# A change to a kernel

A Trainium2 kernel in raw Bass. Each change is traced through the code before it is run; then its result is given, and at the end why.

## The inputs

From the reference program:

~~~python
kernel_name = 'mk_seq_preln_d1_jaxref_r4_4ca510'
~~~

The reference program's inputs, by name, type and shape:

~~~text
L0_attn_hidden_states: float32 [2, 2048, 256]
L0_attn_w_qkv: float32 [768, 256]
L0_attn_b_qkv: float32 [768]
L0_ffn_ln1_w: float32 [256]
L0_ffn_ln1_b: float32 [256]
L0_ffn_ln2_w: float32 [256]
L0_ffn_ln2_b: float32 [256]
L0_ffn_conv_w: float32 [256, 1, 3]
L0_ffn_attn_w: float32 [256, 768]
L0_ffn_proj_w: float32 [256, 256]
L0_ffn_router_w: float32 [256, 4]
L0_ffn_expert_wv: float32 [4, 256, 2048]
L0_ffn_expert_proj: float32 [4, 1024, 256]
~~~

## The kernel

This version passes the check below. Parts that the changes do not touch are left out, as marked.

~~~python
import concourse.bass as bass
from concourse import mybir
from contextlib import ExitStack
FP32 = mybir.dt.float32
BF16 = mybir.dt.bfloat16
FP32R = mybir.dt.float32r
ALU = mybir.AluOpType
ACT = mybir.ActivationFunctionType
AX = mybir.AxisListType
B = 2
T = 2048
C = 256
P = 128
NT = T // P
CH = C // P
H = 16
D = C // H
HG = 4
NG = H // HG
QC = 512
NC = T // QC
TC = QC // P
VW = D + 1
# ... lines 24 to 27 left out
F = 4 * C
NE = B * NT + E4 - 1
# ... lines 30 to 34 left out
N = B * NT
class Phase:
    def __init__(self, nc, ctx, tag):
        self.nc, self.ctx, self.tag = nc, ctx, tag
    def sb(self, name, shape, dt):
        return self.ctx.enter_context(self.nc.sbuf_tensor(name + self.tag, shape, dt))
    def right(self, name, shape, dt):
        return self.ctx.enter_context(self.nc.sbuf_tensor(name + self.tag, shape, dt, side="right"))
    def sem(self, name):
        return self.ctx.enter_context(self.nc.semaphore(name + self.tag))
class Norm:
# ... lines 46 to 60 left out
    def add_rows(self, dve, X, n):
        return dve.bn_stats(self.st[:, n, :], X[:, n, :])
    def sum_up(self, dve, b, last):
# ... lines 64 to 71 left out
        dve.tensor_scalar(self.ve[:, 1, t], self.mv[:, t, 1], 1.0 + EPS, EPS * EPS, ALU.mult, ALU.add).then_inc(self.var_ready, 1)
# ... lines 73 to 90 left out
def local_phase(nc, PS, V, X, norm, later, src, w_dram, bias_c, bias_v, even_odd, identf, x_out):
    ctx = ExitStack()
    with ctx:
        ph = Phase(nc, ctx, "A")
        sb, sem = ph.sb, ph.sem
        G = N // TC
        R = 4
        NB = QC // HD
        W = sb("W", [P, CH, 3 * C], FP32)
        IDF = norm.IDF
# ... lines 101 to 115 left out
        mx = sb("mx", [P, R * NB], FP32)
        sm = sb("sm", [P, R * NB, HD], FP32)
        pr = sb("pr", [P, 2, R, 2, 2 * CH, P // HD, HD], FP32)
        yT = sb("yT", [P, HG, D, P], FP32)
        rd = sb("rd", [P, 2, TC, HG], FP32)
        yo = sb("yo", [P, 4, HG, TC, D], FP32)
        pT = PS[:, 0, 0:C].rearrange("p (c t) -> p c t", c=CH)
        pQ = PS[:, 1, :]
        pV = PS[:, 2, 0:C]
        pO = PS[:, 3, :]
        pY = [PS[:, i, :] for i in (2, 0)]
        pS = PS[:, 4:8, :]
        S3 = pS.rearrange("p r (n k) -> p (r n) k", k=HD)
        consts = sem("consts")
# ... lines 130 to 152 left out
        NU = HG * D // TC
        WEIGH = {(k, i): [TC * (k - 1) + i] for k in range(1, G + 1) for i in range(TC)}
        WEIGH.update({(NC + 1, i): [] for i in (0, 1)})
        WEIGH.update({(NC + 1, 2 + u): [TC * NC + 2 * u, TC * NC + 2 * u + 1] for u in (0, 1)})
        TURNS = {(NC + 1, 0): range(0, NU // 2), (NC + 1, 1): range(NU // 2, NU), (G, TC - 1): range(NU, 2 * NU)}
        block = ctx.enter_context(nc.Block())
        @block.sync
        def _(sp):
            for k in range(G):
                b, c = divmod(k, NC)
                sp.dma_start(X[:, TC * k:TC * (k + 1), :], src(b)[:, TC * c:TC * (c + 1), :]).then_inc(rows[k], 16)
            for dst, s in later:
                sp.dma_start(dst, s).then_inc(norm.loaded, 16)
            for k in range(G):
                b, c = divmod(k, NC)
                sp.wait_ge(x_ready, D // TC * (k + 1))
                sp.dma_start(x_out(b)[:, TC * c:TC * (c + 1), :], X[:, TC * k:TC * (k + 1), :]).then_inc(norm.x_stored, 16)
        @block.gpsimd
        def _(pool):
            pool.memset(V[:, :, :, D:VW], 1.0).then_inc(ones, 1)
            pool.memset(ZB[:, :], 0.0).then_inc(ones, 1)
            pool.memset(pr[:, :, :, :, :, :, :], 0.0).then_inc(ones, 1)
            for u in range(B * NU):
                g, q = divmod(u, D // TC)
                x = X[:, HG * g:HG * (g + 1), TC * D * q:TC * D * (q + 1)].rearrange("p j (s d) -> p j s d", d=D)
# ... lines 178 to 180 left out
        def _(act):
            act.dma_start(IDF[:, :], identf).then_inc(consts, 16)
            act.dma_start(W[:, :, :], w_dram).then_inc(consts, 16)
            act.dma_start(BC[:, :, :], bias_c).then_inc(consts, 16)
            act.dma_start(BV[:, :], bias_v).then_inc(consts, 16)
            act.dma_start(EO[:, :], even_odd).then_inc(consts, 16)
# ... lines 187 to 190 left out
            def rows_out(n):
                k, i = divmod(n, TC)
# ... lines 193 to 197 left out
            def heads_out(k, u):
                a, f = divmod(u, CH)
# ... lines 200 to 212 left out
            def values_out(n):
# ... lines 214 to 217 left out
                act.activation(yT[:, :, :, P // D * i:P // D * (i + 1)].rearrange("p g s a -> p g a s"),
                               pO.rearrange("p (g a s) -> p g a s", g=HG, s=D), ACT.Copy).then_inc(yt_ready, 1)
            act.wait_ge(consts, N_CONST)
# ... lines 221 to 236 left out
            norm.root(act, 0)
        @block.vector
        def _(dve):
# ... lines 240 to 244 left out
            def variances(k):
                dve.wait_ge(rows[k], 16)
                t = slice(TC * k, TC * (k + 1))
                for n in range(TC * k, TC * (k + 1)):
                    last = dve.bn_stats(st[:, n, :], X[:, n, :])
# ... lines 250 to 254 left out
            def inverses(k):
# ... lines 256 to 258 left out
            def normalise(n):
                if n >= 4:
                    dve.wait_ge(tp_done, n - 3)
                dve.tensor_scalar(hn[:, n % 4, :], X[:, n, :], mv[:, n, 0:1], rs[:, n:n + 1],
                                  ALU.subtract, ALU.mult).then_inc(hn_ready, 1)
            def values(n):
                dve.wait_ge(v_done, n + 1)
                dve.tensor_tensor(V[:, n, :, 0:D], pV.rearrange("p (h d) -> p h d", h=H),
                                  BV[:, :].rearrange("p (h d) -> p h d", h=H), ALU.add).then_inc(v_ready, 1)
            def subtract(k):
# ... lines 269 to 271 left out
                link(dve.reduce_max(mx[:, :], S3, AX.X))
                dve.tensor_tensor(sm[:, :, :], S3, mx[:, :].unsqueeze(2).broadcast_to([P, R * NB, HD]), ALU.subtract)\
# ... lines 274 to 285 left out
            def results(u):
                dve.wait_ge(y_done, u + 1)
                o = pY[u % 2].rearrange("p (s j w) -> p s j w", s=TC, j=HG)
# ... lines 289 to 291 left out
                dve.tensor_tensor(yo[:, u % 4, :, :, :].rearrange("p j s d -> p s j d"), o[:, :, :, 0:D],
                                  rd[:, u % 2, :, :].unsqueeze(3).broadcast_to([P, TC, HG, D]), ALU.mult).then_inc(y_ready, 1)
            dve.wait_ge(consts, N_CONST)
            dve.tensor_scalar(BQ[:, :], BC[:, 0, :], D ** -0.5, None, ALU.mult).then_inc(bias_ready, 1)
            dve.tensor_tensor(BK[:, :, :], BC[:, 1, :].unsqueeze(2).broadcast_to([P, CH, 2]),
                              EO[:, :].unsqueeze(1).broadcast_to([P, CH, 2]), ALU.mult).then_inc(bias_ready, 1)
            dve.wait_ge(ones, 3)
            variances(0)
            inverses(0)
# ... lines 301 to 303 left out
            for k in range(-2, G + 1):
                for i in range(TC):
                    n = TC * (k + 2) + i + 2
                    if n < N:
                        if n % TC == 0:
                            inverses(n // TC)
# ... lines 310 to 318 left out
                    if k == G and i == 0:
                        dve.wait_ge(x_ready, NU)
                        for m in range(NT):
                            last = norm.add_rows(dve, X, m)
                        norm.sum_up(dve, 0, last)
# ... lines 324 to 328 left out
        def _(pe):
# ... lines 330 to 339 left out
            def heads(k, u):
                a, f = divmod(u, CH)
# ... lines 342 to 349 left out
            def values(n):
                k, i = divmod(n, TC)
# ... lines 352 to 358 left out
            def scores(k):
# ... lines 360 to 373 left out
            def weigh(n):
                k, i = divmod(n, TC)
# ... lines 376 to 381 left out
                for f in range(CH):
                    for r in range(R):
                        for e in range(2):
                            h = 2 * R * f + 2 * r + e
                            g, j = divmod(h, HG)
                            last = pe.matmul(pO[HD * j:HD * j + VW, g * P:(g + 1) * P], V[:, n, h, :],
                                             pr[:, i // 2, r, i % 2, 2 * f + e, :, :].rearrange("p j q -> p (j q)"), start=True, stop=True)
                last.then_inc(pv_done, 1)
            def turn_back(u, v_begun, t_begun):
                b, v = divmod(u, NU)
                g, q = divmod(v, D // TC)
# ... lines 393 to 399 left out
                for s in range(TC):
                    last = pe.transpose(pY[u % 2][:, s * P:(s + 1) * P], yT[:, g, TC * q + s, :], IDF[:, :])
                last.then_inc(y_done, 1)
            pe.wait_ge(consts, N_CONST)
            pe.wait_ge(ones, 3)
            pe.matmul(pO, ZB[:, 0:P], ZB[:, :], start=True, stop=True)
            for k in range(-2, G + 1):
                if 0 <= k < G:
                    scores(k)
# ... lines 409 to 418 left out
def project_phase(nc, PS, V, X, norm, con, pt, stacks):
    ctx = ExitStack()
    with ctx:
        ph = Phase(nc, ctx, "PB")
        sb, sem = ph.sb, ph.sem
        W, RC, RS, LW, LB, CW = con.W, con.RC, con.RS, con.LW, con.LB, con.CW
        IDF, mv, rs = norm.IDF, norm.mv, norm.rs
        hT = sb("hT", [P, CH, B, T + 2], FP32)
# ... lines 427 to 433 left out
        pT = [PS[:, i, 0:CH * P].rearrange("p (c t) -> p c t", c=CH) for i in (0, 1)]
        pQ = [PS[:, i, :] for i in (2, 3)]
        pV = [PS[:, i, 0:C] for i in (4, 5)]
        pP = [PS[:, i, :].rearrange("p (n t) -> p n t", n=4) for i in (6, 7)]
# ... lines 438 to 458 left out
        def _(sp):
            for k in range(N // TC):
                b, c = divmod(k, NC)
                sp.wait_ge(pbd_ready, TC * (k + 1))
                sp.wait_ge(pba_ready, TC * (k + 1))
                sp.dma_start(pt[b].rearrange("n p t -> p n t")[:, :, c * QC:(c + 1) * QC], PB[:, k % 2, :, :].bitcast(FP32))\
                  .then_inc(pt_stored[k % 2], 16)
                if 0 < k <= NC:
                    sp.wait_ge(pt_stored[(k - 1) % 2], 16 * ((k - 1) // 2 + 1))
                    for dst, rows in stacks(k - 1):
                        sp.dma_start(dst, rows).then_inc(norm.stk_loaded[0], 16)
            for i in range(2):
                sp.wait_ge(pt_stored[i], 16 * (N // TC // 2))
            sp.wait_ge(norm.x_stored, 16 * B * NC)
        @block.gpsimd
        def _(pool):
# ... lines 475 to 484 left out
        def _(act):
            def normalise(n):
# ... lines 487 to 490 left out
                act.activation(hn[:, n % 4, :], X[:, n, :], ACT.Identity, scale=rs[:, 1, n:n + 1], bias=shift[:, n:n + 1]).then_inc(hn_ready, 1)
            def evacuate(n):
                b, i = divmod(n, NT)
# ... lines 494 to 499 left out
            def values(n):
                act.wait_ge(qkv_done, n + 1)
                act.activation(V[:, n, :, 0:D], pV[n % 2].rearrange("p (h d) -> p h d", h=H), ACT.Copy).then_inc(v_ready, 1)
            def parts_out(n):
                k, i = divmod(n, TC)
# ... lines 505 to 508 left out
            act.wait_ge(norm.loaded, con.N_CONST)
# ... lines 510 to 512 left out
            for s in range(N + LP + 1):
# ... lines 514 to 521 left out
                if s == ROOTS:
                    norm.root(act, 1)
        @block.vector
        def _(dve):
# ... lines 526 to 530 left out
            def shifts(b):
                t = slice(NT * b, NT * (b + 1))
                link(norm.invert(dve, b))
                dve.scalar_tensor_tensor(out=shift[:, t], in0=mv[:, t, 0], scalar=-1.0, in1=rs[:, 1, t], op0=ALU.mult, op1=ALU.mult)\
                   .then_inc(shift_ready, 1)
            def convolve(k):
                b, q = divmod(k, NC)
# ... lines 538 to 540 left out
                for tap in range(3):
                    for c in range(CH):
                        dst = hc[:, k % 2, c, :]
                        past = hT[:, c, b, q * QC + tap:(q + 1) * QC + tap]
                        if tap == 0:
                            last = dve.tensor_scalar(dst, past, CW[:, c, 0:1], None, ALU.mult)
                        else:
                            last = dve.scalar_tensor_tensor(out=dst, in0=past, scalar=CW[:, c, tap:tap + 1], in1=dst,
                                                            op0=ALU.mult, op1=ALU.add)
# ... lines 550 to 552 left out
            def rotate(n):
# ... lines 554 to 562 left out
                for lo in (0, half):
                    hi = half - lo
                    dve.tensor_tensor(rb4[:, :, :, lo:lo + half], s4[:, :, :, hi:hi + half],
                                      RS[:, i, :, lo:lo + half].unsqueeze(2).broadcast_to([P, 2, H, half]), ALU.mult)
                dve.tensor_tensor(ra4, s4, RC[:, i, :, :].unsqueeze(2).broadcast_to([P, 2, H, D]), ALU.mult)\
                   .then_inc(ro_ready, 1)
            def parts_out(n):
                k, i = divmod(n, TC)
# ... lines 571 to 576 left out
            dve.wait_ge(norm.loaded, con.N_CONST)
            dve.wait_ge(zeroed, 1)
            shifts(0)
            for s in range(-AHEAD, N + LP):
                if 0 <= s < SUMS:
                    for m in (2 * s, 2 * s + 1):
                        last = norm.add_rows(dve, X, NT + m)
                if s == SUMS - 1:
                    norm.sum_up(dve, 1, last)
                if s == INVERSES:
                    shifts(1)
                    link(dve.tensor_tensor(norm.nb[:, :], mv[:, :, 0], rs[:, 0, :], ALU.mult))
                    link(dve.tensor_scalar(norm.nb[:, :], norm.nb[:, :], -1.0, None, ALU.mult))
# ... lines 590 to 596 left out
        def _(pe):
# ... lines 598 to 604 left out
            def project(n):
                k, i = divmod(n, TC)
# ... lines 607 to 624 left out
            pe.wait_ge(norm.loaded, con.N_CONST)
# ... lines 626 to 633 left out
def stack_loads(pt, stk, g, c):
    b, hg = divmod(g, NG)
    half, r0 = divmod(hg * HG * D, P)
    t = slice(c * QC, (c + 1) * QC)
    loads = []
    for n in range(len(PARTS_Q)):
        for a in range(2):
            part = (PARTS_Q, PARTS_K)[a][n]
            rows = pt[b, 4 * part + 2 * a + half, r0:r0 + HG * D, t].rearrange("(j x d) t -> x d j t", x=2, d=D)
            for x in range(2):
                r = R_BASE[x] + n * D
                loads.append((stk[:, :, :, :].bitcast(FP32)[r:r + D, a, :, t], rows[x]))
    return loads
class Results:
    def __init__(self, nc, ctx, V, dram, inverses):
        ph = Phase(nc, ctx, "Y")
        self.N = B * NG * NC
        self.CHUNKS = [2, 0, 3, 1]
        self.dram = dram
        self.inverses = inverses
# ... lines 654 to 656 left out
        self.YT = [V[:, NT * b:NT * (b + 1), :, :].rearrange("p n h w -> p (n h w)")[:, 0:CH * T].rearrange("p (c t) -> p c t", c=CH)
                   for b in range(B)]
# ... lines 659 to 665 left out
        self.loaded = [[ph.sem(f"loaded{b}{c}") for c in range(NC)] for b in range(B)]
    def collect(self, sp, n):
        sp.wait_ge(self.ready, n + 1)
        sp.wait_ge(self.den_free, max(1, n))
        for j in range(HG):
# ... lines 671 to 674 left out
    def put_inverses(self, sp, n):
        sp.wait_ge(self.inverted, n + 1)
        sp.dma_start(self.inverses[n % 2].rearrange("j (p t) -> (j p) t", p=HD), self.SUM[:, n % 2, :]).then_inc(self.inverses_put, 16)
    def spread(self, sp, n):
        sp.wait_ge(self.inverses_put, 16 * (n + 1))
        for j in range(HG):
            sp.dma_start(self.DEN[HD * j:HD * j + D, n % 2, :],
                         self.inverses[n % 2, j:j + 1, :].broadcast_to([D, QC])).then_inc(self.den_put[n % 2], 16)
    def scale(self, pool, n):
        pool.wait_ge(self.den_put[n % 2], 64 * (n // 2 + 1))
        pool.tensor_tensor(self.OT[:, n % 2, :], self.OT[:, n % 2, :], self.DEN[:, n % 2, :], ALU.mult).then_inc(self.den_free, 1)
    def store(self, sp, n):
        g, q = divmod(n, NC)
        b, hg = divmod(g, NG)
        c = self.CHUNKS[q]
        half, r0 = divmod(hg * HG * D, P)
        sp.wait_ge(self.den_free, n + 2)
        for j in range(HG):
            sp.dma_start(self.dram[b, half, r0 + D * j:r0 + D * (j + 1), c * QC:(c + 1) * QC],
                         self.OT[HD * j:HD * j + D, n % 2, :]).then_inc(self.stored[n % 2], 16)
    def wait_stored(self, sp, n):
        for i in range(2):
            sp.wait_ge(self.stored[i], 64 * ((n - i + 1) // 2))
# ... lines 698 to 704 stand in the diff
        sb, sem = ph.sb, ph.sem
        GG = B * NG
        E = HG
        LEAD = 21
        PVLAG = 2
        STACKS = 16
        NPAR = 2
        PAST = 9
        CHUNKS = [2, 0, 3, 1]
# ... lines 714 to 721 left out
        STEPS = [(c, kt, max(0, kt - TC * c) * P) for c in CHUNKS
                 for kt in spread(range(TC * c), range(TC * c, TC * (c + 1)), of_steps)]
        PAIRS = [(c, i, k, p) for c in CHUNKS
                 for i, k in spread([(i, k) for i in range(TC) for k in range(c)], [(i, c) for i in reversed(range(TC))], of_pairs)
                 for p in range(HG // 2)]
        NS = len(STEPS)
        assert len(PAIRS) == 2 * NS
        BEGIN = [min(s for s in range(NS) if STEPS[s][0] == c) for c in CHUNKS]
        LAST = [max(s for s in range(NS) if STEPS[s][0] == c) for c in CHUNKS]
        TAKEN = [max(n for n in range(2 * NS) if PAIRS[n][0] == c) // 2 - LEAD for c in CHUNKS]
        MROW = {t + 2: q for q, t in enumerate(TAKEN)}
        RESULT = {s + PVLAG + 2: q for q, s in enumerate(LAST)}
# ... lines 734 to 747 stand in the diff
        def masked(kind, g, m):
            return kind == "scores" and PAIRS[m][0] == PAIRS[m][2]
# ... lines 750 to 776 stand in the diff
        consts = sem("consts")
        masks = sem("masks")
        zeroed = sem("zeroed")
        on_ready = sem("on_ready")
        ones_put = sem("ones_put")
        stk_loaded = norm.stk_loaded
# ... lines 783 to 789 stand in the diff
        pv_done = sem("pv_done")
        early_done = sem("early_done")
        N_LOAD = 2 * 2 * len(PARTS_Q) * NC
        block = ctx.enter_context(nc.Block())
        @block.sync
        def _(sp):
            def background(s):
                g, r = divmod(s, NS)
                if r < STACKS and g + 1 < GG:
                    if r == 0 and g + 1 >= NPAR:
                        sp.wait_ge(s_done, E * NS * (g + 2 - NPAR))
                    sp.wait_ge(s_done, max(1, E * s))
                    loads = [load for c in range(NC) for load in stack_loads(pt, stk[(g + 1) % NPAR], g + 1, c)]
                    for dst, rows in loads[r * N_LOAD // STACKS:(r + 1) * N_LOAD // STACKS]:
                        sp.dma_start(dst, rows).then_inc(stk_loaded[(g + 1) % NPAR], 16)
                elif later:
                    sp.wait_ge(s_done, E * s)
                    dst, rows = later.pop(0)
                    sp.dma_start(dst, rows).then_inc(early_done, 16)
                elif constants:
                    sp.wait_ge(s_done, E * s)
                    dst, rows = constants.pop(0)
# ... lines 812 to 821 stand in the diff
                    sp.wait_ge(m_loaded, 64 * n)
# ... lines 823 to 835 stand in the diff
            later = list(early)
            n_early = len(later)
# ... lines 838 to 846 stand in the diff
                for g, q in results_of(s - 5):
                    res.put_inverses(sp, NC * g + q)
                for g, q in results_of(s - 6):
                    res.spread(sp, NC * g + q)
                for g, q in results_of(s - PAST):
                    res.store(sp, NC * g + q)
                if 0 <= s < NS * GG:
                    background(s)
            res.store(sp, res.N - 2)
            sp.wait_ge(early_done, 16 * n_early)
# ... lines 857 to 863 stand in the diff
                for x in range(2):
                    r = R_BASE[x] + R_MAX
                    pool.dma_start(stk32[g][r:r + 1, 1, :, :].rearrange("o p (n q) -> o (p n) q", q=QC),
                                   ON.unsqueeze(1).broadcast_to([1, HG // 2 * NC, QC])).then_inc(ones_put, 16)
            pool.wait_ge(ones_put, 16 * 2 * NPAR)
            for n in range(res.N - 1):
                res.scale(pool, n)
        @block.scalar
        def _(act):
            act.wait_ge(zeroed, 1)
            act.wait_ge(masks, 3)
            for s in range(NS * GG + PVLAG + 2):
                for e in range(E):
                    if s < NS * GG:
                        off = STEPS[s % NS][2]
# ... lines 879 to 883 left out
                    if e == 0:
                        g, r = divmod(s - PVLAG - 1, NS)
                        if r in LAST and g >= 0:
                            n = NC * g + LAST.index(r)
                            act.wait_ge(pv_done, NS * g + r + 1)
                            if n >= 2:
                                act.wait_ge(res.stored[n % 2], 64 * (n // 2))
                            act.activation(OT[:, n % 2, :], pO, ACT.Copy).then_inc(res.ready, 1)
        @block.vector
        def _(dve):
            def take_scores(g, m, n):
                c, i, k, p = PAIRS[m]
                q = NC * g + CHUNKS.index(c)
                dve.wait_ge(m_put, n + 1)
# ... lines 898 to 917 stand in the diff
            for kind, g, m in order:
# ... lines 919 to 930 stand in the diff
                res.invert(dve, n)
        @block.tensor
# ... lines 933 to 946 stand in the diff
                w = width(c, i, k)
                out = pM[n % 2]
                for x in range(2):
                    r = rows_of(x, R_MAX)
                    last = pe.matmul(out[:, x, 0:w], stk[g % NPAR][r, 0, p, qt * P:(qt + 1) * P],
                                     stk[g % NPAR][r, 1, p, k * QC:k * QC + w], start=True, stop=k != c)
                if k == c:
                    pe.wait_ge(masks, 3)
                    for x in range(2):
                        r = rows_of(x, P // 2)
                        pe.matmul(out[:, x, w - P:w], HV[r, 0, :], MQ[r, 0, :], start=False, stop=False)
                    for x in range(2):
# ... lines 959 to 976 stand in the diff
                if heads[0] == 0 and r in BEGIN:
                    pe.wait_ge(m_loaded, 64 * (NC * g + CHUNKS.index(c) + 1))
                diagonal = kt >= TC * c
                for e in heads:
                    n = E * s + e
                    if n >= 3:
                        pe.wait_ge(e_done, n - 2)
                    rows = rows_of(e % 2, R_MAX + 1)
                    last = pe.matmul(pS[n % 3][:, off:QC], stk[g % NPAR][rows, 1, e // 2, kt * P:(kt + 1) * P],
# ... lines 986 to 995 left out
            def weigh(s, half):
                g, r = divmod(s, NS)
                b, hg = divmod(g, NG)
                c, kt, off = STEPS[r]
                if half == 0:
                    pe.wait_ge(e_done, E * (s + 1))
                    if r in BEGIN:
                        pe.wait_ge(res.ready, NC * g + CHUNKS.index(c))
# ... lines 1004 to 1009 left out
                for j in range(HG):
                    last = pe.matmul(pO[HD * j:HD * j + VW, cols], V[:, NT * b + kt, HG * hg + j, :],
# ... lines 1012 to 1014 left out
            for s in range(FIRST, END):
# ... lines 1016 to 1019 left out
                items = beside(s)
                now = 0 <= s < NS * GG
                late = 0 <= s - PVLAG < NS * GG
                begins = late and (s - PVLAG) % NS in BEGIN
                for t in items[:1]:
                    item(*t)
                if now:
                    score(s, (0, 1))
                if late and not begins:
                    weigh(s - PVLAG, 0)
                for t in items[1:2]:
                    item(*t)
                if now:
# ... lines 1033 to 1040 stand in the diff
    ctx = ExitStack()
    with ctx:
        ph = Phase(nc, ctx, "C")
        sb, sem = ph.sb, ph.sem
        LG = mem.LG
        NR = 4
        LAG, BACK = 2, 9
        NV = 16
        PW, RW = mem.PW, mem.RW
        YY = sb("YY", [P, NV, C], FP32)
# ... lines 1051 to 1060 left out
        pP = [PS[:, i, 0:C] for i in range(NP_)]
        pH = [PS[:, i, 0:C].rearrange("p (c t) -> p c t", c=CH) for i in (4, 5)]
        pL = PS[:, 6, 0:N * E4]
# ... lines 1064 to 1080 left out
        def _(sp):
            def rows_in(k):
                t = slice(TC * k, TC * (k + 1))
                sp.dma_start(RES[:, t, :], x1d[:, t, :]).then_inc(x1_loaded[k], 16)
            rows_in(0)
            res.collect(sp, res.N - 1)
            rows_in(1)
            rows_in(2)
            res.put_inverses(sp, res.N - 1)
            res.wait_stored(sp, res.N - 1)
            for f in range(CH):
                res.load(sp, 1, f, 0)
            res.spread(sp, res.N - 1)
            rows_in(3)
            res.store(sp, res.N - 1)
            res.wait_stored(sp, res.N)
            for c in range(1, NC):
                for f in range(CH):
                    res.load(sp, 1, f, c)
                rows_in(NC + c - 1)
# ... lines 1101 to 1108 left out
        def _(pool):
            res.scale(pool, res.N - 1)
# ... lines 1111 to 1115 left out
        def _(act):
            act.wait_ge(mem.loaded, 16 * mem.n_loads)
            for n in range(N + BACK):
                k, i = divmod(n - BACK + 2, TC)
# ... lines 1120 to 1123 left out
                if n < N:
# ... lines 1125 to 1128 left out
                    act.activation(YY[:, n % NV, :], RES[:, n, :], ACT.Identity, scale=norm.rs[:, 0, n:n + 1],
                                   bias=norm.nb[:, n:n + 1]).then_inc(y0_ready, 1)
                m = n - BACK
                if m >= 0:
# ... lines 1133 to 1135 left out
                    for c in range(CH):
                        last = act.activation(hT[:, m % NR, c, :], pH[m % 2][:, c, :], ACT.Identity,
                                              scale=mem.LNW[:, c:c + 1], bias=mem.LNB[:, c:c + 1])
                    last.then_inc(hT_ready, 1)
        @block.vector
        def _(dve):
# ... lines 1142 to 1146 left out
            for s in range(N + TC + 1):
                if s == 3:
                    res.invert(dve, res.N - 1)
# ... lines 1150 to 1168 left out
                if 0 <= m < N:
                    dve.tensor_scalar(H2[:, m, :], YY[:, m % NV, :], mv[:, m, 0:1], rs[:, m:m + 1], ALU.subtract, ALU.mult)\
# ... lines 1171 to 1175 left out
        def _(pe):
            def project(n):
                b, i = divmod(n, NT)
                pe.wait_ge(res.loaded[b][i // TC], 16 * CH)
                if n >= NP_:
                    pe.wait_ge(y1_ready, n - NP_ + 1)
                for c in range(CH):
                    last = pe.matmul(pP[n % NP_], res.YT[b][:, c, i * P:(i + 1) * P], PW[:, c, :], start=(c == 0), stop=(c == CH - 1))
                last.then_inc(p_done, 1)
            def transposes_back(m):
# ... lines 1186 to 1188 left out
                for c in range(CH):
                    last = pe.transpose(pH[m % 2][:, c, :], H2[:, m, c * P:(c + 1) * P], mem.IDF[:, :])
# ... lines 1191 to 1196 left out
            pe.wait_ge(mem.loaded, 16 * mem.n_loads)
# ... lines 1198 to 1204 left out
def expert_phase(nc, PS, mem, wp, rows, out):
    ctx = ExitStack()
    with ctx:
        ph = Phase(nc, ctx, "D")
        sb, sem = ph.sb, ph.sem
        LG, WL = mem.LG, mem.WV
# ... lines 1211 to 1226 left out
        base = sb("base", [P, E4], FP32)
# ... lines 1228 to 1230 left out
        place = sb("place", [P, N], FP32)
# ... lines 1232 to 1251 left out
        pG = PS[:, 0:4, :].rearrange("p a b -> p (a b)")
        pU = PS[:, 4:6, :].rearrange("p a (b t) -> p (a b) t", t=P)
        pX = PS[:, 6, 0:C].rearrange("p (c t) -> p c t", c=CH)
        pD = PS[:, 7, 0:C]
        pA = PS[:, 0, 0:E4 * N]
        pB = PS[:, 1, 0:E4 * N]
        pI = PS[:, 2, 0:3 * NE]
# ... lines 1259 to 1263 left out
        pW = [PS[:, i, :] for i in (4, 5, 7)]
# ... lines 1265 to 1290 left out
        o_stored = mem.o_stored
# ... lines 1292 to 1295 left out
        def _(sp):
# ... lines 1297 to 1301 left out
        def _(pool):
# ... lines 1303 to 1311 left out
            for j in range(NE):
                pool.wait_ge(yo_ready, j + 1)
                pool.indirect_dma_start(out, bass.IndirectOffsetOnAxis(ap=dst[:, j:j + 1], axis=0),
                                        yo[:, j % 2, :], None, bounds_check=B * T - 1, oob_is_err=False)\
# ... lines 1316 to 1321 left out
        def _(act):
# ... lines 1323 to 1355 left out
        def _(dve):
# ... lines 1357 to 1361 left out
            dve.tensor_scalar(INEG[:, :], mem.IDF[:, :], -1.0, None, ALU.mult).then_inc(neg_ready, 1)
            dve.wait_ge(mem.loaded, 16 * mem.n_loads)
            link(dve.reduce_max(mxl[:, :], LG[:, :, :], AX.X))
            link(dve.tensor_tensor(ge[:, :, :], LG[:, :, :], mxl[:, :].unsqueeze(2).broadcast_to([P, N, E4]), ALU.is_ge))
            link(dve.tensor_tensor(ge[:, :, :], ge[:, :, :], mem.RANK[:, :].unsqueeze(1).broadcast_to([P, N, E4]), ALU.mult))
            link(dve.reduce_max(mxl[:, :], ge[:, :, :], AX.X))
# ... lines 1368 to 1370 left out
            link(dve.tensor_tensor_scan(inc2, mem.RESET[:, :], tot2, 0.0, ALU.mult, ALU.add))
# ... lines 1372 to 1375 left out
            link(dve.tensor_tensor_scan(ts[:, :], mem.ONE[:, 0:E4], nf[:, :], 0.0, ALU.mult, ALU.add))
            link(dve.tensor_tensor(ts[:, :], ts[:, :], nf[:, :], ALU.subtract))
            link(dve.tensor_scalar(base[:, :], ts[:, :], float(P), None, ALU.mult))
            link(dve.tensor_tensor(inc2, inc2, tot2, ALU.subtract))
            link(dve.tensor_tensor(inc2, inc2, pA, ALU.add))
            link(dve.tensor_tensor(inc_[:, :, :], inc_[:, :, :], base[:, :].unsqueeze(2).broadcast_to([P, E4, N]), ALU.add))
            link(dve.tensor_tensor(inc2, inc2, oh2, ALU.mult))
            link(dve.reduce_sum(slotf[:, :], inc_[:, :, :].rearrange("p e n -> p n e"), AX.X))
# ... lines 1384 to 1386 left out
            link(dve.scalar_tensor_tensor(out=place[:, :], in0=tilef[:, :], scalar=-float(P), in1=slotf[:, :], op0=ALU.mult, op1=ALU.add))
            link(dve.tensor_tensor(TL1[:, :, 0, :], mem.IOTA[:, 0:NE].unsqueeze(1).broadcast_to([P, N, NE]),
                                   tilef[:, :].unsqueeze(2).broadcast_to([P, N, NE]), ALU.is_equal))
            dve.tensor_scalar(TL1[:, :, 1, :], TL1[:, :, 0, :], mem.ROW[:, 0:1], None, ALU.mult).then_inc(one_hot, 1)
            dve.tensor_tensor(TL1[:, :, 2, :], TL1[:, :, 0, :], mem.IOTA[:, 0:N].unsqueeze(2).broadcast_to([P, N, NE]), ALU.mult)\
               .then_inc(one_hot, 1)
            for k in range(TC):
                t = slice(N // TC * k, N // TC * (k + 1))
                dve.tensor_tensor(PL1[:, t, :], mem.IOTA[:, :].unsqueeze(1).broadcast_to([P, N // TC, P]),
                                  place[:, t].unsqueeze(2).broadcast_to([P, N // TC, P]), ALU.is_equal).then_inc(one_hot, 1)
            link(dve.tensor_tensor(cmp_[:, :, :], mem.TILE[:, :].unsqueeze(2).broadcast_to([1, NE, E4 - 1]),
                                   ts[0:1, 1:E4].unsqueeze(1).broadcast_to([1, NE, E4 - 1]), ALU.is_ge))
            link(dve.reduce_sum(eidf[:, :], cmp_[:, :, :], AX.X))
# ... lines 1400 to 1402 left out
            link(dve.scalar_tensor_tensor(out=tokf[:, :], in0=inv[:, 2, :], scalar=float(P), in1=inv[:, 1, :], op0=ALU.mult, op1=ALU.add))
            dve.tensor_copy(src[:, :], tokf[:, :]).then_inc(src_ready, 1)
            link(dve.scalar_tensor_tensor(out=dstf[:, :], in0=inv[:, 0, :], scalar=-float(B * T), in1=tokf[:, :], op0=ALU.mult, op1=ALU.add))
            link(dve.tensor_scalar(dstf[:, :], dstf[:, :], float(B * T), None, ALU.add))
# ... lines 1407 to 1410 left out
            def xT_out(j):
# ... lines 1412 to 1415 left out
                for c in range(CH):
                    last = dve.tensor_scalar(xT[:, c, :], pX[:, c, :], mem.LNW[:, c:c + 1], mem.LNB[:, c:c + 1], ALU.mult, ALU.add)
# ... lines 1418 to 1434 left out
            for j in range(NE):
# ... lines 1436 to 1439 left out
                dve.tensor_tensor(u[:, :], sg[:, :], pG[:, F:2 * F], ALU.mult).then_inc(u_ready, 1)
# ... lines 1441 to 1447 left out
        def _(pe):
            pe.wait_ge(mem.loaded, 16 * mem.n_loads)
            pe.wait_ge(oh_ready, 1)
            pe.matmul(pA, mem.LOWER[:, :], oh2, start=True, stop=True)
            pe.matmul(pB, mem.ONE[:, :], oh2, start=True, stop=True).then_inc(cnt_done, 1)
            def low_part(i):
                pe.wait_ge(high_ready, HIGHS.index(i) + 1)
                for k in range(Q):
# ... lines 1456 to 1458 left out
                    pe.matmul(pW[m % 3], mem.IDF[:, :], part(WL32, i)[:, k * QC:(k + 1) * QC], start=True, stop=False)
# ... lines 1460 to 1469 left out
            def rows_in(j):
# ... lines 1471 to 1473 left out
                for c in range(CH):
                    last = pe.transpose(pX[:, c, :], xs[:, j % NX, c * P:(c + 1) * P], mem.IDF[:, :])
# ... lines 1476 to 1504 left out
            def hidden(j):
# ... lines 1506 to 1508 left out
                for f in range(F // P):
                    last = pe.transpose(pU[:, f, :], u[:, f * P:(f + 1) * P], mem.IDF[:, :])
# ... lines 1511 to 1534 left out
class Memory:
    def __init__(self, nc, ctx, norm, o_stored, projw, rw, ln2w, ln2b, rank, reset, lower, tiles, one, iota, row):
# ... lines 1537 to 1542 left out
        self.IDF = norm.IDF
        self.RANK = ph.right("RANK", [P, E4], FP32)
        self.RESET = ph.right("RESET", [P, E4 * N], FP32)
        self.LOWER = ph.right("LOWER", [P, P], FP32)
        self.ONE = ph.right("ONE", [P, P], FP32)
        self.IOTA = ph.right("IOTA", [P, P], FP32)
        self.ROW = ph.right("ROW", [P, 1], FP32)
        self.TILE = ph.right("TILE", [1, NE], FP32)
        self.o_stored = o_stored
        self.loaded = ph.sem("loaded")
        self.loads = [(self.PW[:, :, :], projw), (self.RW[:, :, :], rw), (self.LNW[:, :], ln2w), (self.LNB[:, :], ln2b),
                      (self.RANK[:, :], rank), (self.RESET[:, :], reset), (self.LOWER[:, :], lower),
# ... lines 1555 to 1561 stand in the diff
        def batch(t):
            r = t.rearrange("(b i p) c -> b p i c", b=B, p=P)
            return lambda b: r[b]
        def across(t):
            return t.rearrange("(n p) c -> p n c", p=P)
        norm = Norm(nc, ctx)
        values = ctx.enter_context(ExitStack())
        V = values.enter_context(nc.sbuf_tensor("V", [P, N, H, VW], FP32))
        inner = ctx.enter_context(ExitStack())
        with ExitStack() as front:
            X = front.enter_context(nc.sbuf_tensor("X", [P, N, C], FP32, side="right"))
            con = Projection(nc, front)
            later = [(con.W[:, :, :], wB), (con.RC[:, :, :, :], ropec), (con.RS[:, :, :, :], ropes),
                     (con.LW[:, :], ln1w), (con.LB[:, :], ln1b), (con.CW[:, :, :], cw)]
            local_phase(nc, PS, V, X, norm, later, batch(x), wA, bAc, bAv, eo, identf, batch(x1d))
            stk0 = inner.enter_context(nc.sbuf_tensor("stk0", [P, 2, HG // 2, T], FP32R))
            project_phase(nc, PS, V, X, norm, con, ptB, lambda c: stack_loads(ptB, stk0, 0, c))
        mem = Memory(nc, ctx, norm, o_stored, projw, rw, ln2w, ln2b, rank, reset, lower, tiles, one, iota, row)
        WV = ctx.enter_context(nc.sbuf_tensor("WV", [P, E4 * CH * 2 * F], FP32R, side="right"))
        step = CH * 2 * F
        WV32 = WV[:, :].bitcast(FP32)
        early = [(WV32[:, e * step + c * 2 * F + k * QC:e * step + c * 2 * F + (k + 1) * QC], wv[e][:, c, k * QC:(k + 1) * QC])
# ... lines 1584 to 1590 stand in the diff
        expert_phase(nc, PS, mem, wp, hr, out)
def kernel(**inputs):
    import ml_dtypes
    import numpy as np
    import concourse.bacc as bacc
    from concourse.bass_utils import run_bass_kernel_spmd as run
    def lay(name):
        return np.ascontiguousarray(inputs[name])
    def halves(w):
        return np.ascontiguousarray(w.reshape(CH, P, -1).transpose(1, 0, 2))
    def col(v):
        return np.ascontiguousarray(v.reshape(CH, P).T)
    inv = (1.0 / (10000.0 ** (np.arange(0, D, 2, dtype=np.float32) / np.float32(D)))).astype(np.float32)
    ang = (np.arange(T, dtype=np.float32)[:, None] * inv[None]).astype(np.float32)
# ... lines 1605 to 1616 left out
    arrays = {
        "x": lay("L0_attn_hidden_states").reshape(B * T, C),
        "wA": halves(np.ascontiguousarray(wq.T)),
# ... lines 1620 to 1623 left out
        "cw": halves(lay("L0_ffn_conv_w").reshape(C, 3)),
        "wB": halves(lay("L0_ffn_attn_w")),
        "ropec": table(cos), "ropes": table(sin),
        "mqk": row_halves(qk_mask), "mkq": row_halves(qk_mask.T),
        "identf": np.eye(P, dtype=np.float32), "identb": np.eye(P, dtype=np.float32).astype(bf),
        "halves": row_halves(np.eye(P, dtype=np.float32)),
    }
    arrays.update({
        "projw": halves(lay("L0_ffn_proj_w")), "rw": halves(lay("L0_ffn_router_w")),
        "ln2w": col(lay("L0_ffn_ln2_w")), "ln2b": col(lay("L0_ffn_ln2_b")),
        "wv": np.ascontiguousarray(lay("L0_ffn_expert_wv").reshape(E4, CH, P, 2 * F).transpose(0, 2, 1, 3)),
        "wp": np.ascontiguousarray(lay("L0_ffn_expert_proj").reshape(E4, F // P, P, C).transpose(0, 2, 1, 3)),
        "rank": np.ascontiguousarray(np.broadcast_to(np.arange(E4, 0, -1, dtype=np.float32)[None], (P, E4))),
        "reset": np.ascontiguousarray(np.broadcast_to((np.arange(E4 * N) % N != 0).astype(np.float32)[None], (P, E4 * N))),
        "lower": (r[:, None] < r[None]).astype(np.float32),
        "tiles": np.arange(NE, dtype=np.float32)[None],
        "one": np.ones((P, P), np.float32),
        "iota": np.ascontiguousarray(np.broadcast_to(np.arange(P, dtype=np.float32)[None], (P, P))),
        "row": np.arange(P, dtype=np.float32)[:, None].copy(),
    })
# ... lines 1644 to 1650 stand in the diff
    build(nc, *args)
    res = run(nc, [{k + "_dram": a for k, a in arrays.items()}], core_ids=[0])
    return res.results[0]["out_dram"].reshape(B, T, C)
~~~

## The check

Each version is built for the chip and then run in the instruction-level simulator with its race detector on. The run must end, and the outputs must be finite and agree with the reference within bounds. A version can fail by a data race, a semaphore race, a deadlock, NaN or inf, wrong values, a read of memory that it has not written, or a refusal by the build. The simulator fills memory that was never written with NaN and refuses most reads of bytes that still belong to an earlier tile.

## Change 1, to the kernel above

~~~diff
--- before.py
+++ after.py
@@ -698,7 +698,7 @@
     def load(self, sp, b, f, c):
         t = slice(c * QC, (c + 1) * QC)
         sp.dma_start(self.YT[b][:, f, t], self.dram[b, f, :, t]).then_inc(self.loaded[b][c], 16)
-def attend_causal(nc, PS, V, norm, mem, res, stk0, pt, mask_q, mask_k, identb, halves, early):
+def attend_causal(nc, PS, V, norm, mem, res, stk0, pt, mask_q, mask_k, rows_max, halves, early):
     ctx = ExitStack()
     with ctx:
         ph = Phase(nc, ctx, "TB")
@@ -734,14 +734,13 @@
         def width(c, i, k):
             return min(QC, P * (TC * c + i + 1) - QC * k)
         def beside(s):
-            items = []
-            if 0 <= s + LEAD < NS * GG:
-                g, r = divmod(s + LEAD, NS)
-                items += [("scores", g, n) for n in (2 * r, 2 * r + 1)]
-            for base in range(s // NS * NS - NS, s // NS * NS + 3 * NS, NS):
-                if 0 <= base < NS * GG and s - base in MROW:
-                    items.append(("maxima", base // NS, MROW[s - base]))
-            return items
+            if not 0 <= s + LEAD < NS * GG:
+                return []
+            g, r = divmod(s + LEAD, NS)
+            return [("scores", g, n) for n in (2 * r, 2 * r + 1)]
+        def maxima_of(s):
+            return [(base // NS, MROW[s - base]) for base in range(s // NS * NS - NS, s // NS * NS + 3 * NS, NS)
+                    if 0 <= base < NS * GG and s - base in MROW]
         def results_of(s):
             return [(base // NS, RESULT[s - base]) for base in range(s // NS * NS - NS, s // NS * NS + NS, NS)
                     if 0 <= base < NS * GG and s - base in RESULT]
@@ -750,27 +749,23 @@
         FIRST, END = -LEAD, NS * GG + PVLAG + 2
         order = [item for s in range(FIRST, END) for item in beside(s)]
         place = {item: n for n, item in enumerate(order)}
-        n_taken = [sum(kind == "scores" for kind, _, _ in order[:n]) for n in range(len(order) + 1)]
         inverses = {}
         for s in range(NS * GG):
             for g, q in results_of(s):
                 near = [item for d in range(2, 5) for item in beside(s + d) if item[0] == "scores"]
                 if near:
                     inverses[min(near, key=lambda item: width(*PAIRS[item[2]][:3]))] = NC * g + q
-        n_turned = [n - n_taken[n] for n in range(len(order) + 1)]
         stk = [stk0, sb("stk1", [P, 2, HG // 2, T], FP32R)]
         stk32 = [t[:, :, :, :].bitcast(FP32) for t in stk]
         PR = sb("PR", [P, NP, QC], FP32)
         OT, DEN = res.OT, res.DEN
-        IDB = sb("IDB", [P, P], BF16)
         HV = sb("HV", [P, 2, P], BF16)
         MQ = sb("MQ", [P, 2, P], BF16)
         MK = sb("MK", [P, 2, P], BF16)
         ZB = sb("ZB", [P, QC], BF16)
         ON = PR[0:1, 0, :]
         mx = sb("mx", [P, 2, HG, TC, NC], FP32)
-        nmb = sb("nmb", [P, 2, HG * TC], BF16)
-        nmr = sb("nmr", [HG * TC, 2, P], FP32)
+        mm = sb("mm", [P, 2, HG * TC], FP32)
         pM = [PS[:, 2 * i:2 * i + 2, :] for i in range(2)]
         pS = [PS[:, i, :] for i in (4, 5, 6)]
         pO = PS[:, 7, :]
@@ -783,7 +778,7 @@
         m_put = sem("m_put")
         m_got = sem("m_got")
         nm_ready = sem("nm_ready")
-        nmr_ready = sem("nmr_ready")
+        m_stored = [sem(f"m_stored{i}") for i in range(2)]
         m_loaded = sem("m_loaded")
         s_done = sem("s_done")
         e_done = sem("e_done")
@@ -812,10 +807,16 @@
                     sp.dma_start(dst, rows).then_inc(mem.loaded, 16)
                 elif g > NG and halves_ahead:
                     values_ahead(s)
-            def maxima(g, q):
+            def put_maxima(g, q):
+                n = NC * g + q
+                sp.wait_ge(nm_ready, n + 1)
+                if n >= 2:
+                    sp.wait_ge(m_loaded, 64 * (n - 1))
+                sp.dma_start(rows_max[n % 2].rearrange("r p -> p r"), mm[:, n % 2, :], allow_slow_non_contiguous=True).then_inc(m_stored[n % 2], 16)
+            def take_maxima(g, q):
                 n = NC * g + q
                 c = CHUNKS[q]
-                sp.wait_ge(nmr_ready, n + 1)
+                sp.wait_ge(m_stored[n % 2], 16 * (n // 2 + 1))
                 if g >= NPAR:
                     sp.wait_ge(s_done, E * NS * (g - NPAR + 1))
                 if n:
@@ -823,13 +824,12 @@
                 for e in range(HG):
                     r = R_BASE[e % 2] + R_MAX
                     sp.dma_start(stk32[g % NPAR][r:r + 1, 0, e // 2, c * QC:(c + 1) * QC],
-                                 nmr[TC * e:TC * (e + 1), n % 2, :]).then_inc(m_loaded, 16)
+                                 rows_max[n % 2, TC * e:TC * (e + 1), :]).then_inc(m_loaded, 16)
             def values_ahead(s):
                 sp.wait_ge(pv_done, NS * NG)
                 res.wait_stored(sp, NC * NG)
                 sp.wait_ge(s_done, E * s)
                 res.load(sp, 0, *halves_ahead.pop(0))
-            sp.dma_start(IDB[:, :], identb).then_inc(consts, 16)
             sp.dma_start(OT[:, 0, 0:2 * P].rearrange("p (x t) -> p x t", x=2), halves).then_inc(consts, 16)
             sp.dma_start(OT[:, 1, 0:2 * P].rearrange("p (x t) -> p x t", x=2), mask_q).then_inc(consts, 16)
             sp.dma_start(OT[:, 1, 2 * P:4 * P].rearrange("p (x t) -> p x t", x=2), mask_k).then_inc(consts, 16)
@@ -838,9 +838,10 @@
             constants = list(mem.loads)
             halves_ahead = [(f, c) for c in range(NC) for f in range(CH)]
             for s in range(FIRST, END):
-                for kind, g, q in beside(s):
-                    if kind == "maxima":
-                        maxima(g, q)
+                for g, q in maxima_of(s - 3):
+                    take_maxima(g, q)
+                for g, q in maxima_of(s + 1):
+                    put_maxima(g, q)
                 for g, q in results_of(s):
                     if NC * g + q < res.N - 1:
                         res.collect(sp, NC * g + q)
@@ -857,7 +858,7 @@
         @block.gpsimd
         def _(pool):
             pool.memset(ZB[:, :], 0.0).then_inc(zeroed, 1)
-            pool.memset(ON, 1.0).then_inc(on_ready, 1)
+            pool.memset(ON, -1.0).then_inc(on_ready, 1)
             pool.memset(DEN[:, :, :], 1.0).then_inc(res.den_free, 1)
             pool.wait_ge(on_ready, 1)
             for g in range(NPAR):
@@ -898,20 +899,13 @@
                 dve.reduce_max(mx[:, q % 2, 2 * p:2 * p + 2, i, k], pM[n % 2][:, :, 0:width(c, i, k)], AX.X).then_inc(m_got, 1)
             def maxima(g, c, n):
                 q = NC * g + CHUNKS.index(c)
-                dve.wait_ge(m_got, n_taken[n])
-                if q >= 2:
-                    dve.wait_ge(nmr_ready, q - 1)
-                dve.reduce_max(nmb[:, q % 2, :], mx[:, q % 2, :, :, 0:c + 1].rearrange("p j i k -> p (j i) k"), AX.X).then_inc(nm_ready, 1)
-            def take_maxima(g, q, n):
-                q = NC * g + q
-                dve.wait_ge(m_put, n + 1)
+                dve.wait_ge(m_got, n)
                 if q >= 2:
                     dve.wait_ge(m_loaded, 64 * (q - 1))
-                dve.tensor_scalar(nmr[:, q % 2, :], pM[n % 2][:, 0, :].bitcast(BF16)[0:HG * TC, 0:P], -1.0, None, ALU.mult)\
-                   .then_inc(nmr_ready, 1)
+                dve.reduce_max(mm[:, q % 2, :], mx[:, q % 2, :, :, 0:c + 1].rearrange("p j i k -> p (j i) k"), AX.X).then_inc(nm_ready, 1)
             first_masked = next(item for item in order if masked(*item))
             def put_masks():
-                dve.wait_ge(consts, 64)
+                dve.wait_ge(consts, 48)
                 dve.tensor_copy(HV[:, :, :].rearrange("p x t -> p (x t)"), OT[:, 0, 0:2 * P]).then_inc(masks, 1)
                 dve.tensor_copy(MQ[:, :, :].rearrange("p x t -> p (x t)"), OT[:, 1, 0:2 * P]).then_inc(masks, 1)
                 dve.tensor_copy(MK[:, :, :].rearrange("p x t -> p (x t)"), OT[:, 1, 2 * P:4 * P]).then_inc(masks, 1)
@@ -919,12 +913,9 @@
                 n = place[kind, g, m]
                 if (kind, g, m) == first_masked:
                     put_masks()
-                if kind == "scores":
-                    take_scores(g, m, n)
-                    if m + 1 == 2 * NS or PAIRS[m + 1][0] != PAIRS[m][0]:
-                        maxima(g, PAIRS[m][0], n + 1)
-                else:
-                    take_maxima(g, m, n)
+                take_scores(g, m, n)
+                if m + 1 == 2 * NS or PAIRS[m + 1][0] != PAIRS[m][0]:
+                    maxima(g, PAIRS[m][0], n + 1)
                 if (kind, g, m) in inverses:
                     res.invert(dve, inverses[kind, g, m])
             for n in range(len(inverses), res.N - 1):
@@ -933,14 +924,10 @@
         def _(pe):
             def rows_of(x, n):
                 return slice(R_BASE[x], R_BASE[x] + n)
-            def banks_free(n):
-                if n >= 2 and order[n - 2][0] == "scores":
-                    pe.wait_ge(m_got, n_taken[n - 1])
-                elif n >= 2:
-                    pe.wait_ge(nmr_ready, n_turned[n - 1])
             def score_max(g, m, n):
                 c, i, k, p = PAIRS[m]
-                banks_free(n)
+                if n >= 2:
+                    pe.wait_ge(m_got, n - 1)
                 if m == 0:
                     pe.wait_ge(stk_loaded[g % NPAR], 16 * N_LOAD * (g // NPAR + 1))
                 qt = TC * c + i
@@ -959,18 +946,8 @@
                         r = rows_of(x, P // 2)
                         last = pe.matmul(out[:, x, w - P // 2:w], HV[r, 1, :], MQ[r, 1, P // 2:P], start=False, stop=True)
                 last.then_inc(m_put, 1)
-            def turn_maxima(g, q, n):
-                q = NC * g + q
-                banks_free(n)
-                pe.wait_ge(nm_ready, q + 1)
-                pe.wait_ge(consts, 64)
-                pe.transpose(pM[n % 2][:, 0, :].bitcast(BF16)[0:HG * TC, 0:P], nmb[:, q % 2, :], IDB[:, :]).then_inc(m_put, 1)
             def item(kind, g, m):
-                n = place[kind, g, m]
-                if kind == "scores":
-                    score_max(g, m, n)
-                else:
-                    turn_maxima(g, m, n)
+                score_max(g, m, place[kind, g, m])
             def score(s, heads):
                 g, r = divmod(s, NS)
                 c, kt, off = STEPS[r]
@@ -1033,8 +1010,6 @@
                     score(s, (2, 3))
                 if late and not begins:
                     weigh(s - PVLAG, 1)
-                for t in items[2:]:
-                    item(*t)
                 if begins:
                     weigh(s - PVLAG, 0)
 def router_phase(nc, PS, mem, norm, res, x1d, rows_out):
@@ -1555,7 +1530,7 @@
                       (self.ONE[:, :], one), (self.TILE[:, :], tiles), (self.IOTA[:, :], iota), (self.ROW[:, :], row)]
         self.n_loads = len(self.loads)
 def build(nc, x, wA, bAc, bAv, eo, ln1w, ln1b, cw, wB, ropec, ropes, mqk, mkq, identf, identb, halves, projw, rw, ln2w, ln2b, wv, wp,
-          rank, reset, lower, tiles, one, iota, row, ptB, x1d, yT, inverses, hr, out):
+          rank, reset, lower, tiles, one, iota, row, ptB, x1d, yT, rows_max, inverses, hr, out):
     with ExitStack() as ctx:
         PS = ctx.enter_context(nc.psum_tensor("PS", [P, 8, QC], FP32))
         o_stored = [ctx.enter_context(nc.semaphore(f"o_stored{i}")) for i in range(2)]
@@ -1584,7 +1559,7 @@
                  for e in range(E4) for c in range(CH) for k in range(2 * F // QC)]
         mem.WV = WV
         res = Results(nc, values, V, yT, inverses)
-        attend_causal(nc, PS, V, norm, mem, res, stk0, ptB, mqk, mkq, identb, halves, early)
+        attend_causal(nc, PS, V, norm, mem, res, stk0, ptB, mqk, mkq, rows_max, halves, early)
         inner.close()
         router_phase(nc, PS, mem, norm, res, across(x1d), across(hr))
         values.close()
@@ -1644,7 +1619,7 @@
     nc = bacc.Bacc("TRN2", target_bir_lowering=False, num_devices=1)
     args = [nc.dram_tensor(k + "_dram", a.shape, mybir.dt.from_np(a.dtype), kind="ExternalInput").ap() for k, a in arrays.items()]
     args.append(nc.dram_tensor("ptB_dram", (B, 8, P, T), FP32, kind="Internal").ap())
-    for k, shape in (("x1d", (B * T, C)), ("yT", (B, CH, P, T)), ("inverses", (2, HG, QC)), ("hr", (B * T, 2 * C))):
+    for k, shape in (("x1d", (B * T, C)), ("yT", (B, CH, P, T)), ("rows_max", (2, HG * TC, P)), ("inverses", (2, HG, QC)), ("hr", (B * T, 2 * C))):
         args.append(nc.dram_tensor(k + "_dram", shape, FP32, kind="Internal").ap())
     o = nc.dram_tensor("out_dram", (B * T, C), FP32, kind="ExternalOutput").ap()
     args.append(o)
~~~

### Trace

1. The hunks, in order.
 - `attend_causal` takes `rows_max` in place of `identb`.
 - `beside` returns scores items only. `maxima_of(s)` is new.
 - `n_taken`, `n_turned`, `IDB`, `nmb` and `nmr` go; `mm` [P,2,16] FP32 comes.
 - Semaphore `nmr_ready` goes; `m_stored[0..1]` comes.
 - sp: `put_maxima` stores `mm` to DRAM `rows_max`, and `take_maxima` loads `stk32` rows from it. The `IDB` load goes. The loop calls take at s-3 and put at s+1.
 - pool: `ON` becomes -1.0.
 - dve: `maxima` writes `mm`, the old `take_maxima` goes, and the `consts` wait is 48.
 - pe: `banks_free` and `turn_maxima` go, and `score_max` waits `m_got`.
 - `build` and `kernel` add `rows_max` (2,16,128).

2. Names and arguments. The DRAM loop appends x1d, yT, rows_max, inverses, hr after ptB, then out. The signature ends `ptB, x1d, yT, rows_max, inverses, hr, out`, so they match. `identb` stays an unused input. SBUF shrinks: `nmr` 1024 B, `IDB` 256 B and `nmb` 64 B per partition leave, and `mm` adds 128 B.

3. Schedule numbers. Chunk c has 8(c+1) pairs. In order 2,0,3,1 that is 24, 8, 32, 16, a total of 80, so NS=40. The last pairs are 23, 31, 63, 79; halved and less 21, TAKEN = -10, -6, 10, 18 and MROW = {-8:0, -4:1, 12:2, 20:3}. For n=0,1,2,3,4,5, T = -8, -4, 12, 20, 32, 36. sp puts at T-1 and takes at T+3. The PE issues the last pair of n at T-2. BEGIN is 0, 12, 16, 32.

4. Does `maxima_of` find each n once? For s=-8, `s // NS * NS` is -40 and the bases run -80 to 40, so base 0 matches. For s=32 the bases are -40, 0, 40, 80; only 40 gives -8. The last is n=31, T=280+20=300, taken at 303, inside END=324. Each is found exactly once.

5. PSUM `pM`. `if n >= 2: pe.wait_ge(m_got, n - 1)`: item n reuses banks 2(n%2) and 2(n%2)+1. Item n-2 was read by the take that raises `m_got` to n-1. As every item now increments `m_put` and `m_got` once, `dve.wait_ge(m_put, n + 1)` counts right too. At n=2 the wait is 1, at n=639 it is 638. Closed.

6. `mx`. `maxima` is called with n+1 and waits `m_got` n+1, which covers every reduce so far, so the read after write holds. Its slot is rewritten by chunk q+2. The old chain through `nm_ready`, the transpose and `m_put` is gone; is the rewrite ordered after the read? Between them lies maxima(q+1), whose `m_got` wait covers takes issued after maxima(q). The Trainium skill's VectorE page says a next op does not start until the pipe empties, and its TensorE page calls the DVE queue strict FIFO. The read is therefore over before the rewrite.

7. `mm` slot. Written by DVE, read by the put DMA after `sp.wait_ge(nm_ready, n + 1)`. The rewrite at q waits `m_loaded` 64(q-1), meaning all loads through q-2. Those loads were issued only after `sp.wait_ge(m_stored[n % 2], 16 * (n // 2 + 1))`, so the store from `mm` had finished. q=2 waits 64, q=5 waits 256. Closed.

8. `rows_max` slot. Put n writes slot n%2; take n reads it after the full `m_stored` count: n=0 at 16, n=2 at 32, n=4 at 48. Put n waits `m_loaded` 64(n-1), the four loads of n-2. The skill's DMA page says the same queue is no substitute for a wait on the full completion count; both directions have one.

9. Semaphore mixing. `m_loaded` is shared by all n, but take n first waits 64*n, so loads of n and n-1 are never both in flight. At s=35, take 4 waits 256, issues loads toward 320, then put 5 waits 256, already met by loads 0 to 3 alone. On `m_stored[0]`, put 2 comes after take 0's loads completed, which followed store 0. No partial counts mix.

10. Deadlock between sp and pe. Put n at sp step T-1 waits for DVE work from PE step T-2. What can hold PE there?
 - `m_loaded` at BEGIN. For n=5, PE step 34 has passed BEGIN 32, needing 256, loaded by take 3 at sp step 23.
 - BEGIN 16 needs n=2: take at 15. Before it, sp needs put 2 at 11 (PE step 10) and `s_done` of `E * 14` from background(14), scores through 13. No need of step 16.
 - BEGIN 40 needs n=4: take at 35, which stands before `res.collect` there.
 - DVE maxima at step 30 (n=4) needs `m_loaded` 192, take 2 at 15.
 - `weigh` of a begin step runs after both items of its step, so `res.ready` does not hold back the pairs of that step.

11. Results on sp. LAST is 11, 15, 31, 39, so collects are at 15, 19, 35, 43. An inversion attached to DVE items at R+2 to R+4 needs collect at R. If it lies at or before step T-2, then R is at most T-4, so sp at T-1 has already issued the collect. The ACT copy of n=2 at step 34 waits the store of 0 at sp step 24. For g=2, take at 75 waits `s_done` 160, scores through step 39. No cycle appears. At start, put 0 at s=-9 waits PE step -10; its masked pairs need `masks` 3, from `consts` 48, exactly three printed loads.

12. Values. Columns of `mm` are (j i), so row TC*e+i is head e, query tile i. The rearranged store sends partition p to column p, and load e takes rows 4e to 4e+3, 512 elements in query order, into the 512-element row of `stk32`. The query side now holds +max and the key side -1.0, giving -max. `score_max` uses R_MAX rows only, so the extra row does not enter maxima. Is the missing bf16 rounding harmful? Any rounding of max in FP32R is the same for all keys of one query, so softmax cancels it.

13. Legality of the new DMAs. The store has 2048 runs of 4 bytes over 16 engines, 128 each plus one, far under 65,535. Dim 0 of the SBUF side is the partition, and no dtype changes. The source of the second load is DRAM with four contiguous 128-element rows, 512 elements matching the destination. The store is slow and carries `allow_slow_non_contiguous=True`; the Trainium skill does not state that keyword, so a small doubt stays with the builder.

14. `ON` read. The pool waits `on_ready` before the four `ones_put` DMAs. Only the constant changes, and `stk` row partner and sign agree by step 12.

15. Weighing. The riskiest new access is the reuse of `rows_max` through DRAM; `sp.wait_ge(m_loaded, 64 * (n - 1))` and the `m_stored` wait close it in both directions. The shifted sp schedule has no cycle by steps 10 and 11. What remains is acceptance of the element-wise store. The forecast is a pass.

Verdict before the run: it passes the check (chance of passing: 86 in 100).

### Result

The version passed the check.

## Why change 1 passed

A near version failed with a semaphore race:

~~~text
SemaphoreRace: SP (I-4708) waits for semaphore $182 m_storedTB >= 16, which can be met by SP (I-4704) (incremented it to 16) and also by SP (I-4706) (incremented it to 32): on hardware the wait may pass after either.
~~~

From that version to this one:

~~~diff
--- before.py
+++ after.py
@@ -779,5 +779,5 @@
         m_got = sem("m_got")
         nm_ready = sem("nm_ready")
-        m_stored = sem("m_stored")
+        m_stored = [sem(f"m_stored{i}") for i in range(2)]
         m_loaded = sem("m_loaded")
         s_done = sem("s_done")
@@ -811,9 +811,11 @@
                 n = NC * g + q
                 sp.wait_ge(nm_ready, n + 1)
-                sp.dma_start(rows_max[n % 2].rearrange("r p -> p r"), mm[:, n % 2, :], allow_slow_non_contiguous=True).then_inc(m_stored, 16)
+                if n >= 2:
+                    sp.wait_ge(m_loaded, 64 * (n - 1))
+                sp.dma_start(rows_max[n % 2].rearrange("r p -> p r"), mm[:, n % 2, :], allow_slow_non_contiguous=True).then_inc(m_stored[n % 2], 16)
             def take_maxima(g, q):
                 n = NC * g + q
                 c = CHUNKS[q]
-                sp.wait_ge(m_stored, 16 * (n + 1))
+                sp.wait_ge(m_stored[n % 2], 16 * (n // 2 + 1))
                 if g >= NPAR:
                     sp.wait_ge(s_done, E * NS * (g - NPAR + 1))
@@ -837,8 +839,8 @@
             halves_ahead = [(f, c) for c in range(NC) for f in range(CH)]
             for s in range(FIRST, END):
+                for g, q in maxima_of(s - 3):
+                    take_maxima(g, q)
                 for g, q in maxima_of(s + 1):
                     put_maxima(g, q)
-                for g, q in maxima_of(s - 3):
-                    take_maxima(g, q)
                 for g, q in results_of(s):
                     if NC * g + q < res.N - 1:
~~~

The easiest place to break is the start of the DRAM round trip. By the code, put 0 stands at sp step -9, and put 1 and take 0 both stand at step -5.

The near version called `put_maxima` before `take_maxima` and used one `m_stored`. Both stores could be in flight when take 0 waited for 16. The message shows this: SP (I-4704) brings the semaphore to 16, I-4706 to 32, and I-4708 waits for 16. These are likely put 0, put 1 and take 0. The DMA page gives the rule: two DMAs in flight on one semaphore can fill a count before the earlier one has landed, and one queue does not order their completion.

Here `then_inc(m_stored[n % 2], 16)` and `sp.wait_ge(m_stored[n % 2], 16 * (n // 2 + 1))` keep neighbours apart. Take also comes first; the smallest gap between puts is 4 steps, so put n+1 follows the wait of take n. Whether either repair alone passes is not run.

Slot reuse is closed by `sp.wait_ge(m_loaded, 64 * (n - 1))`. The same bound already stands in DVE `maxima` as `dve.wait_ge(m_loaded, 64 * (q - 1))`, ahead of the `nm_ready` increment that put awaits, so that added line is a second guard.

The trace in hindsight. The forecast was right. Steps 8 and 9 decided it: per-slot full counts on `m_stored`, and reuse of a slot only after its loads.

Step 9 left out the guard that the new call order adds. Step 6 cited the pipe-empty statement without the VectorE page's qualification that an instruction which is not held starts earlier, so its argument for the chip is thinner than written; the run does not settle that.

The result settles the doubt in step 13 about the builder accepting the 4-byte-run store, and finds none of the cycles sought in steps 10 and 11.

To carry over. When an on-chip hand-off becomes a DMA store and reload, list which stores can be in flight at each wait: give each slot its own semaphore or order the next store after the wait or after the increments that the wait counts, and make slot reuse wait for the full count of the loads that read it.
